# A change to a kernel

A Trainium2 kernel in raw Bass. Each change is traced through the code before it is run; then its result is given, and at the end why.

## The inputs

The reference program's inputs, by name, type and shape:

~~~text
x: float32 [32, 64, 128]
ctx_1024: float32 [32, 1601, 128]
L0_xattn_qkv_w: float32 [384, 128]
L0_xattn_qkv_b: float32 [384]
L0_xattn_sa_out_w: float32 [128, 128]
L0_xattn_sa_out_b: float32 [128]
L0_xattn_in_proj_w: float32 [384, 128]
L0_xattn_in_proj_b: float32 [384]
L0_xattn_mha_out_w: float32 [128, 128]
L0_xattn_mha_out_b: float32 [128]
L0_xattn_lin1_w: float32 [512, 128]
L0_xattn_lin1_b: float32 [512]
L0_xattn_lin2_w: float32 [128, 512]
L0_xattn_lin2_b: float32 [128]
L0_xattn_ln1_g: float32 [128]
L0_xattn_ln1_b: float32 [128]
L0_xattn_ln2_g: float32 [128]
L0_xattn_ln2_b: float32 [128]
L0_xattn_ln3_g: float32 [128]
L0_xattn_ln3_b: float32 [128]
L0_attn_wq: float32 [128, 128]
L0_attn_w_down: float32 [128, 64]
L0_attn_wk_up: float32 [64, 128]
L0_attn_wv_up: float32 [64, 128]
L0_attn_wo: float32 [128, 128]
L0_ffn_gate_weight: float32 [32, 128]
L0_ffn_e_score_correction_bias: float32 [32]
L0_ffn_experts_gate_up: float32 [32, 128, 128]
L0_ffn_experts_down: float32 [32, 128, 64]
L0_ffn_shared_gate_w: float32 [128, 128]
L0_ffn_shared_up_w: float32 [128, 128]
L0_ffn_shared_down_w: float32 [128, 128]
L1_xattn_W_Q: float32 [128, 128]
L1_xattn_b_Q: float32 [128]
L1_xattn_W_K: float32 [128, 128]
L1_xattn_b_K: float32 [128]
L1_xattn_W_V: float32 [128, 128]
L1_xattn_b_V: float32 [128]
L1_xattn_W_O: float32 [128, 128]
L1_xattn_b_O: float32 [128]
L1_attn_Wq: float32 [128, 128]
L1_attn_bq: float32 [128]
L1_attn_Wk: float32 [128, 128]
L1_attn_bk: float32 [128]
L1_attn_Wv: float32 [128, 128]
L1_attn_bv: float32 [128]
L1_attn_Wo: float32 [128, 128]
L1_attn_bo: float32 [128]
L1_attn_Ws1: float32 [128, 64]
L1_attn_bs1: float32 [64]
L1_attn_Ws2: float32 [64, 1]
L1_attn_bs2: float32 [1]
L1_ffn_W_in: float32 [2040, 128]
L1_ffn_b_in: float32 [2040]
L1_ffn_W_out: float32 [128, 2040]
~~~

## The kernel

This version passes the check below. Parts that the changes do not touch are left out, as marked.

~~~python
from contextlib import ExitStack
import numpy as np
import concourse.bass as bass
from concourse import mybir
ALU = mybir.AluOpType
ACT = mybir.ActivationFunctionType
AX = mybir.AxisListType
F32 = mybir.dt.float32
BF16 = mybir.dt.bfloat16
B, S, D, NK = 32, 64, 128, 1601
N = B * S
CH = 512
NC = N // CH
# ... lines 14 to 26 left out
KTILES = [(t * TILE, min(TILE, NK - t * TILE)) for t in range(-(-NK // TILE))]
# ... lines 28 to 34 left out
class Attention:
    def __init__(self, name, heads, cross, masked=False, values_k=D):
        self.name, self.H, self.cross, self.masked, self.values_k = name, heads, cross, masked, values_k
        self.d = D // heads
        self.hg = heads // 4
        self.W = heads * S
        per = 32 // (self.d + 1)
        sizes = [2] * 8 if heads == 16 else [1] * 8
# ... lines 43 to 46 left out
        for i, n in enumerate(sizes):
# ... lines 48 to 61 left out
        self.units = heads // 2
        self.halved = heads == 16
        q4 = 402
        self.kchunks = [(c * q4, min(q4, NK - c * q4)) for c in range(4)] if cross else []
        self.vjobs = [list(range(i, min(i + 4, len(self.tiles)))) for i in range(0, len(self.tiles), 4)]
        self.mjobs = [(u, c0, n) for u in range(4) for c0, n in self.kchunks]
        self.scale = 1.0 / float(np.sqrt(self.d))
        if cross:
            self.score_banks, self.sum_bank, self.work_banks = (3, 3, 4) if self.halved else (4, 4, 3)
            self.stacks = 16 if self.halved else 12
            self.order = [(t[0], int(t[1:])) for t in ORDERS[heads].split()]
# ... lines 73 to 79 left out
    def number_jobs(self):
        self.job_at, self.filled, self.freed, self.owner = {}, {}, {}, []
        count = {"act": 0, "dve": 0}
        def number(*job):
            if job[0] < B:
                self.job_at[job] = range(len(self.owner), len(self.owner) + self.banks_of(job))
                self.owner += [job] * self.banks_of(job)
                self.filled[job] = len(self.job_at)
# ... lines 88 to 106 left out
    def emptied_before(self, job):
        need = {}
        for at in self.job_at[job]:
            if at >= self.work_banks:
                for by, n in self.freed[self.owner[at - self.work_banks]].items():
# ... lines 112 to 114 left out
XA0 = Attention("xa0", 8, True)
SA0 = Attention("sa0", 16, False, masked=True, values_k=64)
XA1 = Attention("xa1", 16, True)
SA1 = Attention("sa1", 16, False, masked=True)
W_PARTS = [("mean", 1), ("centre", D), ("ones", D), ("c_q", D), ("c_k", D), ("c_v", D), ("c_o", D), ("c_wq", D), ("bias", 64),
           ("m_sel", 8), ("quad", 4), ("ident", D), ("xa0_k", D),
           ("xa0_v", XA0.NV), ("xa0_vb", XA0.NV), ("xa0_o", 2 * D), ("xa0_den", 2 * D + 64),
# ... lines 122 to 124 left out
           ("xa1_q", D), ("xa1_k", D), ("xa1_v", XA1.NV), ("xa1_vb", XA1.NV), ("xa1_o", 2 * D),
# ... lines 126 to 131 left out
W_COLS = _o
W_EARLY = W_AT["xa0_v"][0]
B_PARTS = [("ident16", D), ("tree", INNER + LEAVES + 1), ("hm2", 2), ("hm4", 4), ("krow", S), ("qrow", S)]
B_AT, _o = {}, 0
for _n, _w in B_PARTS:
    B_AT[_n] = (_o, _w)
    _o += _w
B_COLS = _o
BIASES = ["c_bq", "c_bk", "c_bv", "c_bo", "g1", "b1", "bq0", "bk0", "bo0", "g2", "b2", "l1b0", "l1b1", "l1b2", "l1b3",
          "l2b", "g3", "b3", "bq1", "bk1", "bo1", "s_bq", "s_bk", "s_bo", "bs1", "bs2", "thr0", "thr1"]
BIAS_AT = {n: i for i, n in enumerate(BIASES)}
assert len(BIASES) <= 64
def kernel_body(nc, xT, ctxT, wpack, bpack, experts, picks, trees, outT):
    ROUTED = nc.dram_tensor("routed", (E, N), F32, kind="Internal").ap()
    ctx = ExitStack()
    with ctx:
        def sb(name, shape, dt):
            return ctx.enter_context(nc.sbuf_tensor(name, shape, dt))
        sems = {}
        def sem(name):
            if name not in sems:
                sems[name] = ctx.enter_context(nc.semaphore(name))
            return sems[name]
        ps = ctx.enter_context(nc.psum_tensor("ps", [128, 8, 512], F32))
        W = sb("W", [128, W_COLS], F32)
        WB = sb("WB", [128, B_COLS], BF16)
        X = sb("X", [128, N], F32)
        T = sb("T", [128, N], F32)
        ABO = sb("ABO", [128, 8192], F32)
        A = ABO[:, 0:N]
        Bt = ABO[:, N:2 * N]
        C = sb("C", [128, N], F32)
        QS = sb("QS", [128, 4, N], BF16)
# ... lines 165 to 170 stand in the diff
        QW = sb("QW", [128, 8, 8 * S], BF16)
        HM = sb("HM", [128, 2], BF16)
        Pb = sb("Pb", [128, 4, 1024], F32)
        VS = sb("VS", [128, 2, 8 * 3 * PAD], F32)
        OE = sb("OE", [128, 2, 4 * S], F32)
        BV = sb("BV", [128, 4], F32)
        MX = sb("MX", [128, 2, 32], F32)
        MG = sb("MG", [128, 2, 8], F32)
        MH = sb("MH", [128, 2, 16, 2], BF16)
        epst = sb("epst", [128, 1], F32)
        WARM = sb("WARM", [128, 1], F32)
        DEV = sb("DEV", [128, 16], F32)
        COL = sb("COL", [128, 16], F32)
        DEC = sb("DEC", [128, 2, CH], BF16)
        NSB = sb("NSB", [B, 2, S], BF16)
        def w(name, a=0, b=None, rows=128):
            o, n = W_AT[name]
            return W[0:rows, o + a:o + (n if b is None else b)]
        def wb(name, rows=128):
            o, n = B_AT[name]
            return WB[0:rows, o:o + n]
        def bias(name, rows=128):
            o = W_AT["bias"][0] + BIAS_AT[name]
            return W[0:rows, o:o + 1]
        def ck(t, c):
            return t[:, c * CH:(c + 1) * CH]
        def hi_bank(c):
            return ps[:, 4 + c, :]
        def lo_bank(c):
            return ps[:, c, :]
        def spread(role, eng, call, c, ready):
# ... lines 202 to 209 left out
            return spread_s, NC * call + 1
        def layernorm(role, eng, call, src, dst, ready, gain=None, shift=None, banks_ready=None):
            mean_s, xc_s, sq_s, var_s, sd_s, rc_s, scaled_s, out_s = (
                sem(f"ln_{k}") for k in ("mean", "centred", "square", "var", "dev", "recip", "scaled", "out"))
            n = call * NC
            rows = call + (call > 0)
# ... lines 216 to 292 left out
        def split_rows(role, eng, call, done, stacked, kind, by_act):
            stacked_s = sem(f"stacked_{kind}")
            if role in ("sp", "act"):
                eng.wait_ge(done[0], done[1] + NC - 1)
                for g in by_act if role == "act" else [g for g in range(4) if g not in by_act]:
                    for p, part in enumerate((0, 0, 1)):
                        eng.dma_start(stacked[32 * p:32 * p + 32, g, :],
                                      HLQ[32 * g:32 * g + 32, part, :]).then_inc(stacked_s, 16)
            return stacked_s, (call + 1) * 12 * 16
        def split_halves(role, eng, call, done, stacked, kind, by_act=()):
            stacked_s = sem(f"halves_{kind}")
            parts, order = (HLQ, (0, 0, 1)) if kind == "q" else (HL, (0, 1, 0))
            if role == "sp" or role == "act" and by_act:
                eng.wait_ge(done[0], done[1] + NC - 1)
                for g in by_act if role == "act" else [g for g in range(4) if g not in by_act]:
                    for h in range(2):
                        row, c0 = 64 * h, 32 * g + 16 * h
                        if kind == "q":
                            pair = parts[c0:c0 + 16, 0:1, :].broadcast_to([16, 2, N])
                        else:
                            pair = parts[c0:c0 + 16, :, :]
                        eng.dma_start(stacked[row:row + 32, g, :], pair).then_inc(stacked_s, 16)
                        eng.dma_start(stacked[row + 34:row + 50, g, :], parts[c0:c0 + 16, order[2], :]).then_inc(stacked_s, 16)
            return stacked_s, (call + 1) * 16 * 16
        def project_split(role, eng, call, weights, bname, ready, parts, bank=lo_bank):
            pe_s, hi_s, lo_s = sem("proj_sum"), sem("proj_hi"), sem("proj_lo")
            n = call * NC
            for c in range(NC):
                if role == "pe":
                    eng.wait_ge(ready[0], ready[1] + c)
                    nc.tensor.matmul(bank(c), weights, ck(T, c), start=True, stop=True).then_inc(pe_s, 1)
                if role == "act":
                    eng.wait_ge(pe_s, n + c + 1)
                    nc.scalar.activation(ck(parts[:, 0, :], c), bank(c), ACT.Identity,
                                         bias=bias(bname)).then_inc(hi_s, 1)
                if role == "dve":
                    eng.wait_ge(hi_s, n + c + 1)
# ... lines 330 to 335 stand in the diff
        def cross_attention(role, eng, att, part, bname, inputs_ready=None, banks_ready=None):
            t, NE = att.name, att.NE
            Oall = (ABO[:, N:N + B * att.NO] if att.H == 8 else ABO[:, 0:B * att.NO]).rearrange("p (b o) -> p b o", b=B)
            s_ctx = [sem(f"cross_ctx{i}") for i in range(3)]
            s_kst = [sem(f"{t}_kst{i}") for i in range(3)]
            freed = {"act": sem("cross_freed_act"), "dve": sem("cross_freed_dve")}
            filled = sem(f"{t}_filled")
            mx, negm, qbuilt = (sem(f"cross_{k}") for k in ("mx", "negm", "qbuilt"))
            scores, exps, pv, oev, own = (sem(f"cross_{k}") for k in ("scores", "exps", "pv", "oev", "own"))
            ready, vones, bv_rows, bv_cols, bv_out = (sem(f"cross_{k}") for k in ("ready", "vones", "bvr", "bvc", "bvo"))
            past = 1 if att is XA1 else 0
            items = B * past
            units = B * XA0.NE * past
# ... lines 349 to 360 stand in the diff
                return s_kst[b % 3], (b // 3 + 1) * att.stacks * 16
            def work(job):
                banks = att.banks(job)
                return ps[:, banks[0], :] if len(banks) == 1 else ps[:, banks[0]:banks[1] + 1:banks[1] - banks[0], :]
            def banks_free(job):
                for by, count in att.emptied_before(job).items():
                    eng.wait_ge(freed[by], XA0.total[by] * past + count)
            def emptied(job, by):
                return freed[by], XA0.total[by] * past + att.freed[job][by]
            def filled_with(job):
                return filled, att.filled[job]
            def unit(b, x):
                return b * NE + x
            def score_banks(b, x):
                first, last = sorted((2 * unit(b, x) + i) % att.score_banks for i in range(2))
                return ps[:, first:last + 1:last - first, :]
            def buffer(b, x):
                return unit(b, x) % 4
            def pe_keys(b, j):
# ... lines 380 to 399 stand in the diff
                if j == 0:
                    eng.wait_ge(qbuilt, items + b + 1)
                    eng.wait_ge(*kst_landed(b))
                banks_free(job)
                if att.halved:
                    for h in range(2):
                        mm = nc.tensor.matmul(work(job)[:, h, 0:n], QW[half[h], b % 3, g * 128:(g + 1) * 128],
                                              KST[half[h], b % 3, g, c0:c0 + n], start=True, stop=True,
                                              tile_position=(64 * h, 0))
                else:
                    mm = nc.tensor.matmul(work(job)[:, 0:n], QW[0:RAW, b % 3, g * 128:(g + 1) * 128],
                                          KST[0:RAW, b % 3, g, c0:c0 + n], start=True, stop=True)
                mm.then_inc(filled, 1)
            def pe_shift_rows(b, j):
                job = (b, "R", j)
                if j == 0:
                    eng.wait_ge(negm, items + b + 1)
                banks_free(job)
                for g in range(4):
                    for h in range(2) if att.halved else (None,):
                        unit_at, row = (g, 96) if h is None else (2 * g + h, 32 + 64 * h)
                        mm = nc.tensor.matmul(work(job)[row:row + 2, g * 128:(g + 1) * 128], MH[:, b % 2, unit_at, :],
                                              wb("ident16"), start=True, stop=True, tile_position=(0, row))
                mm.then_inc(filled, 1)
            def pe_scores(b, x):
                if x == 0:
                    for by in att.freed[(b, "R", 0)]:
                        eng.wait_ge(*emptied((b, "R", 0), by))
                emptied_exp = unit(b, x) - (1 if att.score_banks == 3 else 2)
                if emptied_exp >= 0:
                    eng.wait_ge(exps, units + emptied_exp + 1)
                out = score_banks(b, x)
                for ti, tile in enumerate(att.exps[x]):
                    k0, n = att.tiles[tile]
                    for g in range(4):
                        if att.halved:
                            for h in range(2):
                                mm = nc.tensor.matmul(out[0:n, h, g * 128:(g + 1) * 128], KST[half[h], b % 3, g, k0:k0 + n],
                                                      QW[half[h], b % 3, g * 128:(g + 1) * 128], start=True, stop=True,
                                                      tile_position=(64 * h, 0))
                        else:
                            mm = nc.tensor.matmul(out[0:n, ti, g * 128:(g + 1) * 128], KST[0:ROWS, b % 3, g, k0:k0 + n],
                                                  QW[0:ROWS, b % 3, g * 128:(g + 1) * 128], start=True, stop=True)
                mm.then_inc(scores, 1)
            def pe_product(b, x):
                if x == 0:
                    eng.wait_ge(*emptied((b, "V", 3), "act"))
                    if b:
                        eng.wait_ge(oev, items + b)
                    else:
                        eng.wait_ge(vones, 2 * past + 2)
                eng.wait_ge(exps, units + unit(b, x) + 1)
                for ti, tile in enumerate(att.exps[x]):
# ... lines 453 to 468 left out
            def pe_value_bias_out():
                eng.wait_ge(bv_cols, past + 1)
# ... lines 471 to 482 left out
            def act_keys(b, j):
                job = (b, "K", j)
                c0, n = att.kchunks[j]
# ... lines 486 to 488 left out
                nc.scalar.activation(keys(b)[:, 0, c0:c0 + n], work(job)[:, 0:n], ACT.Identity, bias=bias(f"bk{t[-1]}")
                                     ).then_inc(freed["act"], 1)
            def act_values(b, j):
# ... lines 492 to 497 left out
                nc.scalar.activation(
                    V[0:n, b % 2, ts[0]:ts[0] + len(ts), 0:att.NV].rearrange("p t (h e) -> p t h e", h=att.H)[:, :, :, 0:att.d],
                    work(job)[0:n, 0:len(ts) * D].rearrange("p (t h e) -> p t h e", t=len(ts), h=att.H),
                    ACT.Copy).then_inc(freed["act"], 1)
            def act_output(b):
                eng.wait_ge(pv, units + (b + 1) * NE)
                if att.pair == 1:
                    nc.scalar.activation(Oall[:, b, :], ps[:, SUM, 0:att.NO], ACT.Copy).then_inc(oev, 1)
                else:
                    if b >= 2:
                        eng.wait_ge(own, 3 * (b - 1))
                    nc.scalar.activation(OE[:, b % 2, :], ps[:, SUM, 0:2 * att.NO], ACT.Copy).then_inc(oev, 1)
            def pool_own(b):
# ... lines 511 to 515 left out
                eng.wait_ge(oev, items + b + 1)
# ... lines 517 to 520 left out
            def act_shift_rows(b):
# ... lines 522 to 524 left out
                nc.scalar.activation(QW[row:row + 2, b % 3, :], work(job)[row:row + 2, :], ACT.Copy).then_inc(freed["act"], 1)
            def dve_keys_low(b, j):
                job = (b, "K", j)
                c0, n = att.kchunks[j]
                eng.wait_ge(*emptied(job, "act"))
                nc.vector.scalar_tensor_tensor(keys(b)[:, 1, c0:c0 + n], work(job)[:, 0:n], bias(f"bk{t[-1]}"),
                                               keys(b)[:, 0, c0:c0 + n], ALU.add, ALU.subtract).then_inc(freed["dve"], 1)
            def dve_maxima(b, j):
                job = (b, "M", j)
                g, c0, n = att.mjobs[j]
                eng.wait_ge(*filled_with(job))
                if j == 0 and b >= 2:
                    eng.wait_ge(negm, items + b - 1)
# ... lines 538 to 541 left out
                elif att.halved:
                    nc.vector.reduce_max(MX[:, b % 2, 2 * j:2 * j + 2], work(job)[:, :, 0:n], AX.X).then_inc(freed["dve"], 1)
                else:
                    nc.vector.reduce_max(MX[:, b % 2, j:j + 1], work(job)[:, 0:n], AX.X).then_inc(freed["dve"], 1)
            def dve_shift(b):
                eng.wait_ge(*emptied((b, "M", len(att.mjobs) - 1), "dve"))
                top = MG[:, b % 2, 0:att.units]
                if att.halved:
                    nc.vector.reduce_max(top.rearrange("p (g h) -> p g h", h=2),
                                         MX[:, b % 2, :].rearrange("p (g c h) -> p g h c", g=4, h=2), AX.X).then_inc(mx, 1)
                else:
                    nc.vector.reduce_max(top, MX[:, b % 2, 0:16].rearrange("p (g c) -> p g c", g=4), AX.X).then_inc(mx, 1)
                eng.wait_ge(mx, 2 * items + 2 * b + 1)
                if b >= 2:
                    eng.wait_ge(*filled_with((b - 2, "R", 0)))
                nc.vector.scalar_tensor_tensor(MH[:, b % 2, 0:att.units, 0], top, -2.0, top, ALU.mult, ALU.add).then_inc(mx, 1)
                eng.wait_ge(mx, 2 * items + 2 * b + 2)
                nc.vector.scalar_tensor_tensor(MH[:, b % 2, 0:att.units, 1], top, -1.0, MH[:, b % 2, 0:att.units, 0],
                                               ALU.mult, ALU.subtract).then_inc(negm, 1)
            def dve_shift_rows(b):
                job = (b, "R", 0)
                eng.wait_ge(*filled_with(job))
                nc.vector.tensor_copy(QW[96:98, b % 3, :], work(job)[96:98, :]).then_inc(freed["dve"], 1)
            def pool_queries(b):
                if b >= 3:
                    eng.wait_ge(scores, units + (b - 2) * NE)
                if b:
                    eng.wait_ge(qbuilt, items + b)
                rows = 64 + HALF if att.halved else RAW
                mask = HM[0:rows, :] if att.halved else wb("hm2", rows=rows)
                nc.gpsimd.tensor_tensor(
# ... lines 573 to 578 stand in the diff
                else:
                    eng.wait_ge(*filled_with((b - 3, "V", len(att.vjobs) - 1)))
                eng.dma_start(context(b), ctxT[b]).then_inc(s_ctx[b % 3], 16)
            def sp_stack(b):
                eng.wait_ge(*emptied((b, "K", 3), "dve"))
                if b >= 3:
                    eng.wait_ge(scores, units + (b - 2) * NE)
                if att.halved:
                    for g in range(4):
                        for h in range(2):
                            a, c0 = 64 * h, 32 * g + 16 * h
                            eng.dma_start(KST[a:a + 32, b % 3, g, :], keys(b)[c0:c0 + 16, :, 0:NK]).then_inc(s_kst[b % 3], 16)
                            eng.dma_start(KST[a + 34:a + 50, b % 3, g, :], keys(b)[c0:c0 + 16, 0, 0:NK]).then_inc(s_kst[b % 3], 16)
                else:
                    for p, term in enumerate((0, 1, 0)):
                        for g in range(4):
                            eng.dma_start(KST[32 * p:32 * p + 32, b % 3, g, :], keys(b)[32 * g:32 * g + 32, term, 0:NK]
                                          ).then_inc(s_kst[b % 3], 16)
            if part == "first":
                for j in range(4):
                    if role == "pe":
                        pe_keys(0, j)
                    if role == "act":
                        act_keys(0, j)
                    if role == "dve":
                        dve_keys_low(0, j)
                if role == "sp":
                    sp_stack(0)
                return emptied((0, "K", 3), "dve")
            if role == "pe":
                eng.wait_ge(sem("ones_set"), 2 + past)
                eng.wait_ge(ready, past + 1)
# ... lines 611 to 654 left out
                            act_keys(b + 2, j)
                act_output(B - 1)
            if role == "dve":
                eng.wait_ge(*banks_ready)
                nc.vector.memset(ps[:, SUM, :], 0.0).then_inc(ready, 1)
                eng.wait_ge(bv_rows, past + 1)
                nc.vector.tensor_copy(BV[:, 0:2], ps[:, SUM, 0:2]).then_inc(bv_cols, 1)
                eng.wait_ge(bv_out, past + 1)
                nc.vector.tensor_tensor(BV[:, 2:3], ps[:, SUM, 8:9], bias(bname), ALU.add)
                for j in range(4):
                    dve_keys_low(1, j)
                for j in range(len(att.mjobs)):
                    dve_maxima(0, j)
                dve_shift(0)
                if att.halved:
                    dve_shift_rows(0)
                for b in range(B):
                    for kind, j in att.order:
                        if kind == "M" and b + 1 < B:
                            dve_maxima(b + 1, j)
                            if j == len(att.mjobs) - 1:
                                dve_shift(b + 1)
                        if kind == "R" and att.halved and b + 1 < B:
                            dve_shift_rows(b + 1)
                        if kind == "H" and b + 2 < B:
                            dve_keys_low(b + 2, j)
            if role == "pool":
                eng.wait_ge(sem("ones_set"), 2 + past)
                for u in range(2):
                    if u:
# ... lines 685 to 695 stand in the diff
                        if kind == "P" and j == -1 and b and att.pair == 2:
                            pool_own(b - 1)
                if att.pair == 2:
                    pool_own(B - 1)
            if role == "sp":
                sp_context(2)
                sp_stack(1)
                sp_context(3)
                for b in range(B):
                    for kind, j in att.order:
                        if kind == "H" and j == 3 and b + 2 < B:
                            sp_stack(b + 2)
                        if kind == "V" and j == 3 and b + 4 < B:
                            sp_context(b + 4)
        def self_attention(role, eng, att, q_stacked, k_stacked, src, banks_ready):
            pairs, kk, rows = B // 2, att.values_k, HALF + 1
            past = 1 if att is SA1 else 0
            Oall = ABO[:, 0:B * att.NO].rearrange("p (b o) -> p b o", b=B)
            filled, mx, negm, qbuilt = (sem(f"self_{k}") for k in ("filled", "mx", "negm", "qbuilt"))
            scores, exps, pv, oev, ready = (sem(f"self_{k}") for k in ("scores", "exps", "pv", "oev", "ready"))
            freed = {"act": sem("self_freed_act"), "dve": sem("self_freed_dve")}
            before = pairs * past
            mask_rows = (sem("mask_rows"), 16 * (4 + 16 * past))
            half = [slice(64 * h, 64 * h + rows) for h in range(2)]
            owner, filled_at, emptied_at, count = [], {}, {}, {"act": 0, "dve": 0}
            emptied_by = {"V": {"dve": 1}, "M": {"dve": 1}, "R": {"act": 1, "dve": 1}}
            first = [("V", 0, 0), ("M", 0, 0), ("M", 0, 1), ("M", 1, 0), ("M", 1, 1), ("R", 0, 0), ("R", 0, 1),
                     ("M", 2, 0), ("M", 2, 1), ("R", 1, 0), ("R", 1, 1)]
            later = [job for p in range(pairs) for job in
                     (("V", p + 1, 0), ("M", p + 3, 0), ("M", p + 3, 1), ("R", p + 2, 0), ("R", p + 2, 1))]
            for job in first + later:
                if job[1] < pairs:
# ... lines 728 to 730 left out
                    for by, n in by_job.items():
                        count[by] += n
                    emptied_at[job] = {by: count[by] for by in by_job}
            def work(job):
                return ps[:, 4 + (filled_at[job] - 1) % 4, :]
            def emptied(job, by):
                return freed[by], past * count[by] + emptied_at[job][by]
# ... lines 738 to 742 left out
            def filled_with(job):
                return filled, past * len(owner) + filled_at[job]
# ... lines 745 to 748 left out
            def pe_values(p):
                bank_free(("V", p, 0))
                nc.tensor.matmul(work(("V", p, 0))[:, 0:att.NV], src[0:kk, 2 * p * S:(2 * p + 2) * S],
                                 w(f"{att.name}_v", rows=kk), start=True, stop=True).then_inc(filled, 1)
            def pe_maxima(p):
# ... lines 754 to 756 left out
                for u in range(2):
                    for g in range(4):
                        for h in range(2):
                            mm = nc.tensor.matmul(work(("M", p, h))[:, (u * 4 + g) * S:(u * 4 + g + 1) * S],
# ... lines 761 to 763 left out
                mm.then_inc(filled, 2)
            def pe_shift_rows(p):
                eng.wait_ge(negm, before + p + 1)
                for u in range(2):
                    bank_free(("R", p, u))
                    for g in range(4):
                        for h in range(2):
                            row = 32 + 64 * h
                            mm = nc.tensor.matmul(work(("R", p, u))[row:row + 2, g * 128:(g + 1) * 128],
                                                  MH[:, p % 2, h * 8 + u * 4 + g, :], wb("ident16"),
                                                  start=True, stop=True, tile_position=(0, row))
                    mm.then_inc(filled, 1)
# ... lines 776 to 789 left out
            def pe_product(p):
# ... lines 791 to 793 left out
                else:
                    eng.wait_ge(ready, past + 1)
# ... lines 796 to 811 left out
            def act_shift_rows(p):
                for u in range(2):
                    eng.wait_ge(*filled_with(("R", p, u)))
                    for row in (32, 96) if u == 0 else (32,):
                        nc.scalar.activation(queries(p, u)[row:row + 2, :], work(("R", p, u))[row:row + 2, :], ACT.Copy
                                             ).then_inc(freed["act"], 1)
            def act_output(p):
                eng.wait_ge(pv, before + p + 1)
                nc.scalar.activation(Oall[:, 2 * p:2 * p + 2, :], ps[:, 2:4, 0:att.NO], ACT.Copy).then_inc(oev, 1)
            def dve_values(p):
# ... lines 822 to 824 left out
                by_head = [x.rearrange("p (g i e) -> p g i e", g=8, i=2)
                           for x in (work(("V", p, 0))[:, 0:att.NV], w(f"{att.name}_vb"))]
                nc.vector.tensor_tensor(VS[:, p % 2, :].rearrange("p (g i e) -> p g i e", g=8, i=3)[:, :, 0:3:2, :],
                                        by_head[0], by_head[1], ALU.add).then_inc(freed["dve"], 1)
            def dve_maxima(p):
                if p >= 2:
                    eng.wait_ge(negm, before + p - 1)
                for h in range(2):
                    eng.wait_ge(*filled_with(("M", p, h)))
                    nc.vector.reduce_max(MX[:, p % 2, 8 * h:8 * h + 8],
                                         work(("M", p, h)).rearrange("p (a c) -> p a c", a=att.units), AX.X
                                         ).then_inc(freed["dve"], 1)
            def dve_shift(p):
# ... lines 838 to 844 left out
                nc.vector.scalar_tensor_tensor(MH[:, p % 2, :, 1], top, -1.0, MH[:, p % 2, :, 0],
                                               ALU.mult, ALU.subtract).then_inc(negm, 1)
            def dve_shift_rows(p):
                eng.wait_ge(*filled_with(("R", p, 1)))
                nc.vector.tensor_copy(queries(p, 1)[96:98, :], work(("R", p, 1))[96:98, :]).then_inc(freed["dve"], 1)
# ... lines 850 to 860 left out
            if role == "pe":
# ... lines 862 to 864 left out
                eng.wait_ge(sem("ones_set"), 3)
# ... lines 866 to 919 left out
        def attention_out(role, eng, att, call, wname, den, bname, dst, residual):
            t = att.name
            Oall = (ABO[:, N:N + B * att.NO] if att.H == 8 else ABO[:, 0:B * att.NO]).rearrange(
                "p (b o) -> p b o", b=B)
            if att is XA1:
                outputs = sem("cross_own"), 3 * B
            else:
                outputs = (sem("cross_oev"), B) if att is XA0 else (sem("self_oev"), B // 2 * (1 + (att is SA1)))
# ... lines 928 to 930 left out
            n = call * NC
# ... lines 932 to 937 left out
            def part(c):
                return slice(c * 128, (c + 1) * 128)
            def pe_denominators(c):
                for r in range(2):
                    for g in range(4):
                        items = Oall[:, nb * c + 2 * g:nb * c + 2 * g + 2, r * S:(r + 1) * S]
                        mm = nc.tensor.matmul(DEN[32 * g:32 * g + 32, part(c)], w(den, r * 32, r * 32 + 32), items,
                                              start=(r == 0), stop=(r == 1), skip_group_check=True, tile_position=(0, 32 * g))
                mm.then_inc(den_s, 1)
            def pe_spread(c):
# ... lines 948 to 951 left out
                for r in range(2):
                    for g in range(4):
                        mm = nc.tensor.matmul(spread_at(r, g), W[32 * g:32 * g + 32, a + r * D:a + (r + 1) * D],
                                              REC[32 * g:32 * g + 32, part(c)], start=True, stop=True,
# ... lines 956 to 963 left out
            def dve_reciprocal(c):
                eng.wait_ge(den_s, n + NC)
                nc.vector.reciprocal(REC[:, part(c)], DEN[:, part(c)]).then_inc(rec_s, 1)
# ... lines 967 to 1003 left out
        def diagonal_attention(role, eng, ready):
# ... lines 1005 to 1033 left out
            for h in range(2):
                cols = slice(8 * h, 8 * h + 8)
                if role == "dve":
# ... lines 1037 to 1040 left out
                    nc.vector.scalar_tensor_tensor(COL[:, cols], hi_bank(2 * h)[:, 0:8], root, DEV[:, cols],
                                                   ALU.mult, ALU.subtract).then_inc(s["rel"], 1)
# ... lines 1043 to 1107 left out
        def rotary(role, eng, call, wname, rows, srcT, ready, parts, sums):
            s = {k: sem(f"rot_{k}") for k in ("pe", "cos", "sin", "rot", "hi", "lo")}
            n = call * NC
            o = W_AT["rope"][0]
            nb = CH // S
            for c in range(NC):
                if role == "pe":
                    eng.wait_ge(ready[0], ready[1] + c)
                    if call:
# ... lines 1117 to 1134 left out
                if role == "act":
                    eng.wait_ge(s["rot"], n + c + 1)
                    nc.scalar.activation(ck(parts[:, 0, :], c), ck(sums, c), ACT.Copy).then_inc(s["hi"], 1)
                if role == "pool":
                    eng.wait_ge(s["hi"], n + c + 1)
                    nc.gpsimd.tensor_tensor(ck(parts[:, 1, :], c), ck(sums, c), ck(parts[:, 0, :], c),
                                            ALU.subtract).then_inc(s["lo"], 1)
            return s["lo"], n + 1
        def moe_stage(role, eng, ready):
            s = {k: sem(f"moe_{k}") for k in ("logit", "score", "chain", "parts", "turned", "weights", "gu", "gate",
                                             "hid", "mid", "down", "out", "xhi", "xlo", "whi", "wlo")}
            NT = N // 128
            at = [0]
            def area(n):
                at[0] += n
                return ABO[:, at[0] - n:at[0]]
# ... lines 1151 to 1163 left out
            assert at[0] <= 2 * N
            XP = HLQ
            WP = ABO[:, 3 * N:3 * N + SLOTS * 2 * D].bitcast(BF16).rearrange("p (s a n) -> p s a n", s=SLOTS, a=2)
# ... lines 1167 to 1174 left out
            if role == "act":
# ... lines 1176 to 1178 left out
                for c in range(NC):
                    eng.wait_ge(ready[0], ready[1] + c)
                    nc.scalar.activation(ck(XP[:, 0, :], c), ck(T, c), ACT.Copy).then_inc(s["xhi"], 1)
            if role == "pool":
                for c in range(NC):
                    eng.wait_ge(s["xhi"], c + 1)
                    nc.gpsimd.tensor_tensor(ck(XP[:, 1, :], c), ck(T, c), ck(XP[:, 0, :], c), ALU.subtract
# ... lines 1186 to 1218 left out
            if role == "act":
                for i, bank in enumerate(turned_banks):
                    eng.wait_ge(s["turned"], i + 1)
                    nc.scalar.activation(ck(BYE, i), ps[0:E, bank, :], ACT.Copy).then_inc(s["weights"], 1)
# ... lines 1223 to 1232 left out
            def up(sweep, item, slot, cc):
# ... lines 1234 to 1243 left out
                else:
                    if cc == 0:
                        eng.wait_ge(s["wlo"], sweep * (NI - 1) + item)
                    for k in range(2):
                        for i, (a, b) in enumerate(((0, 0), (1, 0), (0, 1))):
# ... lines 1249 to 1265 left out
            def act_parts(sweep, item, slot):
# ... lines 1267 to 1271 left out
                nc.scalar.activation(WP[:, slot, 0, :], raw(slot), ACT.Copy).then_inc(s["whi"], 1)
            def pool_parts(sweep, item, slot):
                eng.wait_ge(s["whi"], sweep * (NI - 1) + item)
                eng.sem_inc(sem("pool_settled"), 1)
                nc.gpsimd.tensor_tensor(WP[:, slot, 1, :], raw(slot), WP[:, slot, 0, :], ALU.subtract
# ... lines 1277 to 1315 left out
            for sweep in range(2):
                if role == "pe":
                    up(sweep, 0, None, 0)
                    up(sweep, 0, None, 1)
                    if sweep == 0:
                        eng.wait_ge(s["parts"], 1)
                        for i, bank in enumerate(turned_banks):
# ... lines 1323 to 1509 left out
                    nc.vector.match_replace(LEFT[i], TOP[i], cur, -1.0).then_inc(s["chain"], 1)
                    eng.wait_ge(s["chain"], 2 * i + 2)
                    cur = LEFT[i]
                nc.vector.tensor_scalar(NSB[:, 0, :], cur, 0.0, None, ALU.is_ge).then_inc(s["not"], 1)
                nc.vector.tensor_scalar(NSB[:, 1, :], cur, 0.0, MASKED, ALU.is_ge, ALU.mult).then_inc(s["not"], 1)
            return ready
        def program(role, eng):
            first_w, stream, rest_w = sem("loaded_first"), sem("loaded_stream"), sem("loaded_rest")
            if role == "sp":
                eng.dma_start(W[:, 0:W_EARLY], wpack[:, 0:W_EARLY]).then_inc(first_w, 16)
                load_context(role, eng, XA0, 0)
                eng.dma_start(X[:, :], xT).then_inc(stream, 16)
                eng.dma_start(W[:, W_EARLY:], wpack[:, W_EARLY:]).then_inc(rest_w, 16)
                eng.dma_start(WB[:, :], bpack).then_inc(rest_w, 16)
                load_context(role, eng, XA0, 1)
            if role == "dve":
                nc.vector.memset(epst[:, :], EPS).then_inc(sem("eps_set"), 1)
                nc.vector.memset(HM[:, :], 0.0).then_inc(sem("half_zero"), 1)
                nc.vector.memset(VS[:, :, :].rearrange("p u (g i e) -> p (u g) i e", g=8, i=3)[:, :, 1, :], 0.0
                                 ).then_inc(sem("value_pads"), 1)
            if role == "pool":
                nc.gpsimd.memset(KST[96:98, :, :, :].rearrange("p a g k -> p (a g k)"), 1.0).then_inc(sem("ones_set"), 1)
                nc.gpsimd.memset(QS[96:98, :, :].rearrange("p g n -> p (g n)"), 0.0).then_inc(sem("ones_set"), 1)
            if role == "act":
                eng.wait_ge(sem("eps_set"), 1)
            eng.wait_ge(first_w, 16)
            keys_out = cross_attention(role, eng, XA0, "first", "bo0")
            if role == "pe":
                eng.wait_ge(stream, 16)
            s = layernorm(role, eng, 0, X, T, None, banks_ready=keys_out)
# ... lines 1540 to 1545 stand in the diff
            s = attention_out(role, eng, XA0, 0, "xa0_o", "xa0_den", "bo0", A, T)
            s = layernorm(role, eng, 2, A, T, s, gain="g2", shift="b2")
            s = dense_ff(role, eng, s)
            s = layernorm(role, eng, 3, A, T, s, gain="g3", shift="b3")
            s = add_to_stream(role, eng, s)
            if role == "sp":
                eng.wait_ge(sem("cross_scores"), B * XA0.NE)
                for stacked, line in ((KSA, "krow"), (QS, "qrow")):
                    for row in (HALF, 64 + HALF):
                        eng.dma_start(stacked[row:row + 1, :, :].rearrange("a g (b q) -> a (g b) q", b=B),
                                      wb(line, rows=1).unsqueeze(1).broadcast_to([1, 4 * B, S])).then_inc(sem("mask_rows"), 16)
                eng.wait_ge(sem("half_zero"), 1)
                (hm2, _), (hm4, _) = B_AT["hm2"], B_AT["hm4"]
                for row in (0, 64):
                    eng.dma_start(HM[row:row + 32, :], bpack[0:32, hm2:hm2 + 2]).then_inc(sem("half_mask"), 16)
                    eng.dma_start(HM[row + 34:row + 50, :], bpack[0:16, hm4:hm4 + 2]).then_inc(sem("half_mask"), 16)
                    eng.dma_start(HM[row + HALF:row + HALF + 1, :], bpack[RAW:RAW + 1, hm4:hm4 + 2]).then_inc(sem("half_mask"), 16)
            if role == "pool":
                eng.wait_ge(sem("cross_scores"), B * XA0.NE)
                nc.gpsimd.memset(KST[32:34, :, :, :].rearrange("p a g k -> p (a g k)"), 1.0).then_inc(sem("ones_set"), 1)
                eng.wait_ge(sem("ones_set"), 3)
            s = layernorm(role, eng, 4, X, T, s)
            lat_pe, lat = sem("lat_pe"), sem("lat_out")
            if role == "pe":
                for c in range(NC):
                    eng.wait_ge(s[0], s[1] + c)
                    nc.tensor.matmul(lo_bank(c)[0:64, :], w("down"), ck(T, c), start=True, stop=True).then_inc(lat_pe, 1)
            if role == "act":
                for c in range(NC):
                    eng.wait_ge(lat_pe, c + 1)
                    nc.scalar.activation(C[0:64, c * CH:(c + 1) * CH], lo_bank(c)[0:64, :], ACT.Copy).then_inc(lat, 1)
            q_lo = rotary(role, eng, 0, "sa0_q", D, T, (lat, 1), HLQ, A)
            q_stacked = split_halves(role, eng, 0, q_lo, QS, "q")
            k_lo = rotary(role, eng, 1, "sa0_k", 64, C, (lat, 1), HL, ABO[:, 3 * N:4 * N])
            k_stacked = split_halves(role, eng, 0, k_lo, KSA, "k", (2, 3))
            self_attention(role, eng, SA0, q_stacked, k_stacked, C, (k_lo[0], k_lo[1] + NC - 1))
            s = attention_out(role, eng, SA0, 1, "sa0_o", "den16", None, X, X)
            s = layernorm(role, eng, 5, X, T, s)
            s = moe_stage(role, eng, s)
            if role == "pe":
                eng.wait_ge(s[0], NC)
            if role == "sp":
# ... lines 1588 to 1593 stand in the diff
            s = split_halves(role, eng, 1, q_lo, QS, "q", (2, 3))
            cross_attention(role, eng, XA1, "rest", "bo1", s, (q_lo[0], q_lo[1] + NC - 1))
            s = attention_out(role, eng, XA1, 2, "xa1_o", "den16", "bo1", X, X)
            s = layernorm(role, eng, 7, X, T, s)
            s = choice_stage(role, eng, s)
            q_lo = project_split(role, eng, 2, w("sa1_q"), "s_bq", s, HLQ)
            q_stacked = split_halves(role, eng, 2, q_lo, QS, "q")
            if role == "pe":
                eng.wait_ge(sem("ch_imp"), NC)
            k_lo = project_split(role, eng, 3, w("sa1_k"), "s_bk", (sem("ln_out"), 7 * NC + 1), HL, hi_bank)
            mask_dmas(role, eng, "act", [(1, HALF), (1, 64 + HALF), (0, 64 + HALF)])
            k_stacked = split_halves(role, eng, 1, k_lo, KSA, "k", (0, 1))
            self_attention(role, eng, SA1, q_stacked, k_stacked, T, (k_lo[0], k_lo[1] + NC - 1))
            s = attention_out(role, eng, SA1, 3, "sa1_o", "den16", "s_bo", X, X)
            s = layernorm(role, eng, 8, X, T, s)
            s = tree_stage(role, eng, s)
            return X, s
        block = ctx.enter_context(nc.Block())
        @block.tensor
        def _(eng):
            program("pe", eng)
        @block.vector
        def _(eng):
            program("dve", eng)
        @block.scalar
        def _(eng):
            program("act", eng)
        @block.gpsimd
        def _(eng):
            program("pool", eng)
# ... lines 1624 to 1670 left out
def kernel(**inputs):
# ... lines 1672 to 1674 left out
    i = {k: np.asarray(v) for k, v in inputs.items()}
    z = np.float32
    xT = np.ascontiguousarray(i["x"].reshape(N, D).T)
    ctxT = np.ascontiguousarray(i["ctx_1024"].transpose(0, 2, 1))
    wp = np.zeros((128, W_COLS), z)
    def put(name, a):
# ... lines 1681 to 1683 left out
        wp[:a.shape[0], o:o + n] = a
# ... lines 1685 to 1687 left out
    put("mean", np.full((D, 1), 1.0 / D, z))
# ... lines 1689 to 1692 left out
    for k, n in enumerate("qkv"):
# ... lines 1694 to 1702 left out
    wa, ba = _values(XA0, ip[2 * D:].T, ib[2 * D:])
    put("xa0_v", wa)
    put("xa0_vb", ba)
    put("xa0_o", _outputs(XA0, i["L0_xattn_mha_out_w"].T))
    put_bias("bo0", i["L0_xattn_mha_out_b"])
    put("xa0_den", _denominators(XA0))
# ... lines 1709 to 1757 left out
    wa, ba = _values(XA1, i["L1_xattn_W_V"], i["L1_xattn_b_V"])
    put("xa1_v", wa)
    put("xa1_vb", ba)
    put("xa1_o", _outputs(XA1, i["L1_xattn_W_O"]))
# ... lines 1762 to 1795 left out
    for hg, dd in ((2, 16), (4, 8)):
        heads = (rows[:, None] // dd == np.arange(hg)[None, :]).astype(z)
        put16(f"hm{hg}", np.concatenate([heads, np.ones((3, hg), z)]))
# ... lines 1799 to 1803 left out
    for name, a in (("xT", xT), ("ctxT", ctxT), ("wpack", wp), ("bpack", bp), ("experts", experts), ("picks", picks),
# ... lines 1805 to 1808 left out
    args.append(nc.dram_tensor("outT", (D, N), F32, kind="ExternalOutput").ap())
# ... lines 1810 to 1812 left out
~~~

## The check

Each version is built for the chip and then run in the instruction-level simulator with its race detector on. The run must end, and the outputs must be finite and agree with the reference within bounds. A version can fail by a data race, a semaphore race, a deadlock, NaN or inf, wrong values, a read of memory that it has not written, or a refusal by the build. The simulator fills memory that was never written with NaN and refuses most reads of bytes that still belong to an earlier tile.

## Change 1, to the kernel above

~~~diff
--- before.py
+++ after.py
@@ -165,6 +165,8 @@
         HL = sb("HL", [128, 2, N], BF16)
         HLQ = ABO[:, 2 * N:3 * N].bitcast(BF16).rearrange("p (a n) -> p a n", a=2)
         CT = sb("CT", [128, 2, NK], F32)
+        CL = sb("CL", [128, NK], BF16)
+        WS = sb("WS", [128, 2, 2, D], BF16)
         KST = sb("KST", [128, 3, 4, NK], BF16)
         KSA = KST[:, :, :, :].rearrange("p a g k -> p (a g k)")[:, 0:4 * N].rearrange("p (g n) -> p g n", g=4)
         V = sb("V", [128, 2, len(KTILES), 144], F32)
@@ -330,6 +332,18 @@
                     nc.vector.scalar_tensor_tensor(ck(parts[:, 1, :], c), bank(c), bias(bname), ck(parts[:, 0, :], c),
                                                    ALU.add, ALU.subtract).then_inc(lo_s, 1)
             return lo_s, n + 1
+        def split_weights(role, eng, att, call):
+            hi_s, lo_s = sem("weights_hi"), sem("weights_lo")
+            if role == "pool":
+                eng.wait_ge(sem("ones_set"), 2 + call)
+            values = w(f"{att.name}_v").rearrange("p (h e) -> p h e", e=att.d + 1)[:, :, 0:att.d]
+            for k, full in enumerate((w(f"{att.name}_k").rearrange("p (h e) -> p h e", e=att.d), values)):
+                hi, lo = [WS[:, k, part, :].rearrange("p (h e) -> p h e", e=att.d) for part in range(2)]
+                if role == "act":
+                    nc.scalar.activation(hi, full, ACT.Copy).then_inc(hi_s, 1)
+                if role == "pool":
+                    eng.wait_ge(hi_s, 2 * call + k + 1)
+                    nc.gpsimd.tensor_tensor(lo, full, hi, ALU.subtract).then_inc(lo_s, 1)
         def load_context(role, eng, att, item):
             if role == "sp":
                 eng.dma_start(CT[:, item, :], ctxT[item]).then_inc(sem(f"cross_ctx{item}"), 16)
@@ -349,12 +363,18 @@
             spare = T if past else A
             SUM = att.sum_bank
             half = [slice(64 * h, 64 * h + HALF) for h in range(2)]
-            def heads(x):
-                return x.rearrange("p (h e) -> p h e", e=att.d + 1)[:, :, 0:att.d]
             def keys(b):
                 return C[:, :].bitcast(BF16).rearrange("p (a n) -> p a n", a=2) if b % 2 else HL
             def context(b):
                 return CT[:, b % 3, :] if b % 3 < 2 else spare[:, 0:NK]
+            def context_hi(b):
+                return context(b).bitcast(BF16).rearrange("p (n t) -> p n t", t=2)[:, :, 1]
+            def context_lo(b):
+                if b % 3 == 2:
+                    return CL[:, :]
+                return ABO[:, 3 * N:4 * N].bitcast(BF16)[:, b % 3 * N:b % 3 * N + NK]
+            def lowered(b):
+                return sem("cross_low"), items + b + 1
             def context_in(b):
                 return s_ctx[b % 3], 16 * (len(range(b % 3, B, 3)) * past + b // 3 + 1)
             def kst_landed(b):
@@ -380,20 +400,27 @@
                 job = (b, "K", j)
                 c0, n = att.kchunks[j]
                 if j == 0:
-                    eng.wait_ge(*context_in(b))
+                    eng.wait_ge(*(lowered(b) if b else context_in(b)))
                 banks_free(job)
-                nc.tensor.matmul(work(job)[:, 0:n], w(f"{t}_k"), context(b)[:, c0:c0 + n],
-                                 start=True, stop=True).then_inc(filled, 1)
+                if b:
+                    for i, (wp, moving) in enumerate(((0, context_hi(b)), (1, context_hi(b)), (0, context_lo(b)))):
+                        mm = nc.tensor.matmul(work(job)[:, 0:n], WS[:, 0, wp, :], moving[:, c0:c0 + n],
+                                              start=(i == 0), stop=(i == 2))
+                else:
+                    mm = nc.tensor.matmul(work(job)[:, 0:n], w(f"{t}_k"), context(b)[:, c0:c0 + n], start=True, stop=True)
+                mm.then_inc(filled, 1)
             def pe_values(b, j):
                 job = (b, "V", j)
+                if b == 0 and j == 0:
+                    eng.wait_ge(sem("weights_lo"), 2 * past + 2)
+                    eng.wait_ge(*lowered(0))
                 banks_free(job)
                 for i, tile in enumerate(att.vjobs[j]):
                     k0, n = att.tiles[tile]
-                    mm = nc.tensor.matmul(heads_out(work(job)[0:n, i * D:(i + 1) * D]), context(b)[:, k0:k0 + n],
-                                          heads(w(f"{t}_v")), start=True, stop=True)
+                    for k, (still, wp) in enumerate(((context_hi(b), 0), (context_hi(b), 1), (context_lo(b), 0))):
+                        mm = nc.tensor.matmul(work(job)[0:n, i * D:(i + 1) * D], still[:, k0:k0 + n],
+                                              WS[:, 1, wp, :], start=(k == 0), stop=(k == 2))
                 mm.then_inc(filled, 1)
-            def heads_out(x):
-                return x.rearrange("p (h e) -> p h e", e=att.d)
             def pe_maxima(b, j):
                 job = (b, "M", j)
                 g, c0, n = att.mjobs[j]
@@ -573,6 +600,10 @@
                     QW[0:rows, b % 3, :].rearrange("p (g h q) -> p g h q", g=4, h=2),
                     QS[0:rows, :, b * S:(b + 1) * S].unsqueeze(2).broadcast_to([rows, 4, 2, S]),
                     mask.unsqueeze(1).unsqueeze(3).broadcast_to([rows, 4, 2, S]), ALU.mult).then_inc(qbuilt, 1)
+            def pool_context_low(b):
+                eng.wait_ge(*context_in(b))
+                nc.gpsimd.tensor_tensor(context_lo(b), context(b), context_hi(b), ALU.subtract
+                                        ).then_inc(sem("cross_low"), 1)
             def sp_context(b):
                 if b == 2:
                     eng.wait_ge(sem("proj_sum"), NC * (past + 1))
@@ -685,11 +716,16 @@
                         eng.wait_ge(vones, 2 * past + 1)
                     nc.gpsimd.memset(V[:, u, :, 0:att.NV].rearrange("p t (h e) -> p t h e", h=att.H)[:, :, :, att.d],
                                      1.0).then_inc(vones, 1)
+                pool_context_low(0)
+                pool_context_low(1)
                 eng.wait_ge(vones, 2 * past + 2)
                 eng.wait_ge(*inputs_ready)
                 pool_queries(0)
                 pool_queries(1)
+                pool_context_low(2)
                 for b in range(B):
+                    if b + 3 < B:
+                        pool_context_low(b + 3)
                     for kind, j in att.order:
                         if kind == "M" and j == 0 and b + 2 < B:
                             pool_queries(b + 2)
@@ -1540,6 +1576,7 @@
             s = diagonal_attention(role, eng, s)
             s = layernorm(role, eng, 1, A, T, s, gain="g1", shift="b1")
             eng.wait_ge(rest_w, 32)
+            split_weights(role, eng, XA0, 0)
             q_lo = project_split(role, eng, 0, w("c_wq"), "bq0", s, HLQ)
             s = split_rows(role, eng, 0, q_lo, QS, "q", (2, 3))
             cross_attention(role, eng, XA0, "rest", "bo0", s, (q_lo[0], q_lo[1] + NC - 1))
@@ -1588,6 +1625,7 @@
                 eng.wait_ge(s[0], NC)
             load_context(role, eng, XA1, 0)
             load_context(role, eng, XA1, 1)
+            split_weights(role, eng, XA1, 1)
             keys_out = cross_attention(role, eng, XA1, "first", "bo1")
             s = layernorm(role, eng, 6, X, T, s, banks_ready=keys_out)
             q_lo = project_split(role, eng, 1, w("xa1_q"), "bq1", s, HLQ)
~~~

### Trace

1. The hunks, in order.
- Buffers: new `CL` [128, 1601] BF16 (3202 B) and `WS` [128,2,2,128] BF16 (1024 B).
- `split_weights`: ACT writes the high weights, Pool the low ones, with `weights_hi` and `weights_lo`.
- Views: `heads` goes; `context_hi`, `context_lo` and `lowered` (`cross_low`) arrive. Low parts use `ABO[:, 3N:4N]` or `CL`.
- `pe_keys`: three BF16 products for b>=1, and a changed wait.
- `pe_values`: three BF16 products, two waits at (0,0); `heads_out` goes.
- `pool_context_low`: reads the context and writes its low part.
- Pool loop: items 0, 1, 2 first, then b+3 at the head of trip b.
- Two calls of `split_weights`.

2. Views and legality. Little-endian FP32 has its top 16 bits in the second BF16 slot, so `[:, :, 1]` is the truncated value. The slice holds 3202 BF16 elements, which is 1601 pairs. The start is 2 bytes past the word, and the Trainium skill's SBUF page allows any multiple of the element size. Inner step 2 stays in the partition. Key chunks are 402 columns (last 395), under 512. The stationary operand has n tile columns. Pool takes FP32 and BF16 and writes BF16 in SBUF, the form already used by `moe_stage`, and touches no PSUM. The operands are legal.

3. Weight layout. For XA0 the value slice has 8 groups of 17 with 16 kept; for XA1 16 groups of 9 with 8 kept. Both give 128 dense columns in `(h e)` order, the order that `heads_out` gave. The keys are already 128 columns. `act_values` still reads `(t h e)`. All `WS` elements are written: k=0,1 and part 0 by ACT, part 1 by Pool.

4. Are the weights ready? Both calls follow `eng.wait_ge(rest_w, 32)`. Pool waits `weights_hi` 1 then 2 (call 0), 3 then 4 (call 1). `pe_values(0,0)` waits `weights_lo` 2, later 4. Could `pe_keys(1,0)` run before `pe_values(0,0)` and read `WS` too early? It waits `lowered(1)`, count 2, later 34. Pool issues that subtraction after both weight subtractions. Each Q7 core goes through its own 16 partitions in instruction order, and completion needs all eight cores. The count therefore covers the weights as well.

5. Is any `cross_low` count skipped? Prologue gives 1, 2, 3. Trip 0 does item 3 (count 4), trip 15 item 18 (count 19), trip 28 item 31 (count 32); trips 29 to 31 add none. XA1 starts at `items`=32 and ends at 64. All waits use `items + b + 1`, so they match.

6. Overwriting a low slot. Item 3 writes where item 0 was, `ABO` BF16 columns 0:1601; item 4 uses 2048:3649, item 5 `CL`. Before writing, Pool waits `context_in(b+3)`. That DMA is issued after `filled_with((b, "V", last))`, so the keys and values of item b have been read. Item 18 waits on V of 15, item 31 on V of 28. PE matmuls complete in program order, so no low slot is overwritten under a read.

7. Overwriting a raw context. Can the DMA of b+3 overtake Pool's read of b? V of b follows a PE wait on `lowered(b)`: at `pe_keys(b,0)` for b>=1, and explicitly at `pe_values(0,0)` for item 0. SP then waits on V. The same chain orders the removed PE wait on `context_in(b)`: Pool meets the ctx count before the next increment can be issued. Item 1 also has its Pool wait. No semaphore race appears.

8. Can Pool's head-of-trip wait make a cycle? Pool trip b needs context b+3, which SP issues in trip b-1 after V of b. SP's `V` trigger at trip b pairs with `sp_context(b+4)`, waiting on V of b+1, so V runs one item ahead. PE trip b-1 needs low b+1, made at Pool trip b-2, and queries b, also made at trip b-2. `act_output` needs `own` from two items earlier, made on an earlier Pool trip too. At trip 0, context 3 needs V(0,3) and `sp_stack(1)`. Those need low 0 and 1, both in Pool's prologue. At trip 28 the dependence is on V(28,3) from PE trip 27, again backwards. The PE trip lines and most of ACT's are left out, but the printed DVE and SP trips agree with this spacing. The order closes.

9. Is `ABO[:, 3N:4N]` free? `DEN` and the layout of `NO` are partly left out. The slices `r*S` with r=0,1 give NO=128, so XA0's `Oall` is N:3N and XA1's is 0:2N. `HLQ` is 2N:3N and context 2 of XA0 is in 0:NK. Nothing printed in the cross stage touches 3N:4N. Before XA1, `WP` lives there; context 0 is loaded by SP only after its wait on the MoE output count NC, and Pool waits for that context. Before XA0, Pool has waited on ACT's weight copies, which follow ACT's part of `diagonal_attention` and layernorm 1. The scratch of `layernorm` is left out; for XA1 Pool's write can overlap the tail of layernorm 6, so this remains an unseen risk.

10. PSUM groups. In one V bank up to four tiles use columns i*128, and each group of three finishes before the next `start`. By the Trainium skill's PSUM page a start clears bits over the bank's quadrants but not data, so completed tiles stay. Keys own their bank for one group. `banks_free` still stands before either, and only the last matmul increments `filled`.

11. Precision. Truncated high plus rounded low leaves about 2^-16 relative; the dropped low×low term is similar. Queries and keys were already carried as two BF16 parts in the scores. The values become less exact than FP32, which could turn a near-tied route or tree choice, though the error is near 1e-5.

12. Space. Growth is 4226 B per partition. `W_COLS`, `PAD` and `INNER` are left out, so the total cannot be formed. Three semaphore names are added. A left-out use of `heads` cannot be excluded, but no printed line has one.

13. The riskiest access is Pool rewriting a low slot at the head of trip b, closed by `context_in(b+3)` behind V of b. Remaining doubts are hidden scratch at 3N:4N, space and near-tied choices. The forecast is a pass.

Verdict before the run: it passes the check (chance of passing: 76 in 100).

### Result

The version passed the check. It also gave the right result on a Trainium2 chip.

## Why change 1 passed

A near version failed with a data race:

~~~text
RaceCondition: Serialization hazard (Pool instruction with Q7 core 0 writing SBUF partitions 96-111 then Pool instruction with Q7 core 6 writing SBUF partitions 96-111): the earlier instruction is Pool instruction #6 and engine Pool is only synchronized with Pool instructions through #4 when the current instruction issues; two Q7 cores both reading, or both writing, the same 16 SBUF partitions at the same time can corrupt data and hang the Pool engine (seen on trn2 hardware). Make the Pool engine wait for the earlier instruction's completion before it issues the current one.
Earlier instruction:
[cut]
~~~

From that version to this one:

~~~diff
--- before.py
+++ after.py
@@ -335,4 +335,6 @@
         def split_weights(role, eng, att, call):
             hi_s, lo_s = sem("weights_hi"), sem("weights_lo")
+            if role == "pool":
+                eng.wait_ge(sem("ones_set"), 2 + call)
             values = w(f"{att.name}_v").rearrange("p (h e) -> p h e", e=att.d + 1)[:, :, 0:att.d]
             for k, full in enumerate((w(f"{att.name}_k").rearrange("p (h e) -> p h e", e=att.d), values)):
~~~

The weakest place is Pool's first full-height write. `program` has Pool memset `KST[96:98, ...]` and `QS[96:98, ...]`. Both operands start at partition 96, so Q7 core 0 does them. The new subtraction in `split_weights` starts at partition 0, so core 6 handles partitions 96-111. Queue order does not hold one core for another. The Trainium skill's GPSIMD page says that consecutive Pool instructions are no barrier between cores. The message gives the deciding rule: two cores must not both be writing the same 16 partitions at once, even in different buffers.

`eng.wait_ge(sem("ones_set"), 2 + call)` makes Pool wait for both memsets before the first subtraction. The near version lacked only this wait. It failed with core 0 and then core 6 on partitions 96-111, Pool being synchronized only through #4 while the earlier instruction is #6. That instruction is likely the `QS` memset; the cut message does not name it. The wait on `weights_hi` counts ACT's copies and says nothing of Pool's memsets.

In the kernel before the change, the same wait, `2 + past`, opened Pool's part of `cross_attention`, after the point where `split_weights` now stands. For call 1 the value is 3, which Pool has already awaited after its `KST[32:34, ...]` memset.

The trace in hindsight. The reasons given leave out the risk that the near version shows. Steps 4 to 8 close the data, slot and cycle questions soundly.
- Step 1 lists `split_weights` "with `weights_hi` and `weights_lo`" and omits its `ones_set` wait.
- Step 4 says "Each Q7 core goes through its own 16 partitions in instruction order". Across different starts this is false: core 0 serves 96-111 for the memsets, core 6 for the subtraction.
- Step 13's "riskiest access is Pool rewriting a low slot" is false: it is Pool's first subtraction after the memsets, closed by the `ones_set` wait.

Steps 8, 9 and 12 rested partly on left-out lines. The pass settles the cycle, scratch, space and near-tie doubts for this version.

To carry over. When a change adds a Pool instruction after Pool instructions whose operands start at another partition, map each one's Q7 cores from its own start.
